# A change to a kernel

A Trainium2 kernel in raw Bass. Each change is traced through the code before it is run; then its result is given, and at the end why.

## The inputs

From the reference program:

~~~python
kernel_name = 'mk_macaron_d2_jaxref_r8_6c8524'
~~~

The reference program's inputs, by name, type and shape:

~~~text
L0_attn_x: float32 [2, 512, 512]
L0_attn_w_attn: float32 [1536, 512]
L0_attn_w_proj: float32 [512, 512]
L0_attn_adapter_wte: float32 [10, 512]
L0_attn_gating: float32 [1]
L0_ffn_W: float32 [512, 512]
L0_ffn_b: float32 [512]
L0_ffn_A: float32 [512, 32]
L0_ffn_Bmat: float32 [32, 512]
L0_ffn_LiMEs: float32 [8, 32]
L1_attn_wq: float32 [4096, 512]
L1_attn_wk: float32 [1024, 512]
L1_attn_wv: float32 [1024, 512]
L1_attn_wo: float32 [512, 4096]
L1_ffn_gate_w: float32 [16, 512]
L1_ffn_w_gate_up: float32 [16, 256, 512]
L1_ffn_w_down: float32 [16, 512, 128]
L1_ffn_shared_w_gate_up: float32 [1024, 512]
L1_ffn_shared_w_down: float32 [512, 512]
~~~

## The kernel

This version passes the check below. Parts that the changes do not touch are left out, as marked.

~~~python
from contextlib import ExitStack
import numpy as np
import concourse.bass as bass
from concourse import mybir
F32 = mybir.dt.float32
F32R = mybir.dt.float32r
BF16 = mybir.dt.bfloat16
U32 = mybir.dt.uint32
ALU = mybir.AluOpType
ACT = mybir.ActivationFunctionType
AX = mybir.AxisListType.X
RMAX = bass.bass_isa.ReduceOp.max
P = 128
B, T, C = 2, 512, 512
NT = B * T // P
TB = T // P
KC = C // P
H0, HD0, AK = 32, 16, 10
GH = P // HD0
NG0 = H0 // GH
PAIRS = GH // 2
# ... lines 22 to 38 left out
    def sb(self, name, shape, dt=F32):
        return self.ctx.enter_context(self.nc.sbuf_tensor(f"{self.name}_{name}", shape, dt))
    def ps(self, name, shape, dt=F32):
        return self.ctx.enter_context(self.nc.psum_tensor(f"{self.name}_{name}", shape, dt))
    def sem(self, name):
        Stage.used.append(self.nc.alloc_semaphore(f"{self.name}_{name}"))
        return Stage.used[-1]
def wait(eng, sem, count):
    if not (isinstance(count, int) and count <= 0):
        eng.wait_ge(sem, count)
# ... lines 49 to 57 left out
def spread(ap, shape):
    return ap.unsqueeze(len(shape) - 1).broadcast_to(shape)
# ... lines 60 to 125 left out
def lime_ffn_stage(nc, env, dram, name):
    x, xhi, xlo, ident = env["x"], env["xhi"], env["xlo"], env["ident"]
    with ExitStack() as ctx:
# ... lines 129 to 134 left out
        peak, peaks, scale = s.sb("peak", [P, 4]), s.sb("peaks", [P, 4]), s.sb("scale", [P, 2])
# ... lines 136 to 289 left out
def moe_stage(nc, env, dram, name):
    x, xhi, xlo, ident = env["x"], env["xhi"], env["xlo"], env["ident"]
    NC = KC * 2 * MI + C
    with ExitStack() as ctx:
# ... lines 294 to 319 left out
        with nc.Block() as block:
            @block.sync
            def _(sp):
# ... lines 323 to 326 left out
                with sp.Fori(0, last_pair) as i:
                    for slot in range(2):
                        wait(sp, wlo_ready[slot], i + 1)
                        sp.dma_start(raw[slot][:, :], dram["moe_w"][bass.ds(2 * i + 2 + slot, 1), :, :].rearrange("a p n -> p (a n)")).then_inc(loaded[slot], 16)
# ... lines 331 to 361 left out
            def _(act):
                def split_hi(slot, n, downs):
                    wait(act, loaded[slot], 16 * n + 16)
                    wait(act, down_ready, downs)
                    act.activation(whi[slot][:, :], raw[slot][:, :], ACT.Copy).then_inc(whi_ready[slot], 1)
                def body(i):
                    last = isinstance(i, int) and i == last_pair
                    for j, (slot, half) in enumerate(STEPS):
# ... lines 370 to 374 left out
                        act.activation(ahi[half][:, :], prod[half][:, :], ACT.Copy).then_inc(ahi_ready, 1)
# ... lines 376 to 382 left out
            def _(pool):
                def split_lo(slot, n):
                    wait(pool, whi_ready[slot], n + 1)
                    pool.tensor_tensor(wlo[slot][:, :], raw[slot][:, :], whi[slot][:, :], ALU.subtract).then_inc(wlo_ready[slot], 1)
# ... lines 387 to 390 left out
            def _(dve):
                def body(i):
                    def add(j):
                        slot, half = STEPS[j]
                        for t in range(TB):
# ... lines 396 to 398 left out
                            dve.scalar_tensor_tensor(out=x[:, tile, :], in0=down[t][:, :],
                                                     scalar=comb[:, tile, bass.ds(2 * i + slot, 1)], in1=x[:, tile, :],
                                                     op0=ALU.mult, op1=ALU.add).then_inc(added[t], 1)
                    for j, (slot, half) in enumerate(STEPS):
# ... lines 403 to 405 left out
                        dve.tensor_tensor(prod[half][:, :], sil[half][:, :], up[half][:, :], ALU.mult).then_inc(prod_ready[half], 1)
                        wait(dve, ahi_ready, 4 * i + j + 1)
                        dve.tensor_tensor(alo[half][:, :], prod[half][:, :], ahi[half][:, :], ALU.subtract).then_inc(alo_ready, 1)
# ... lines 409 to 412 left out
def router_stage(nc, env, dram, name, comb):
    xhi, xlo, ident = env["xhi"], env["xlo"], env["ident"]
    with ExitStack() as ctx:
# ... lines 416 to 421 left out
        one, two = s.sb("one", [P, NT, E1]), s.sb("two", [P, NT, E1])
        mx, sm, rs = s.sb("mx", [P, NT]), s.sb("sm", [P, NT]), s.sb("rs", [P, NT])
        top, at, atf = s.sb("top", [P, NT, 8]), s.sb("at", [P, NT, 8], U32), s.sb("atf", [P, NT, 8])
# ... lines 425 to 430 left out
        with nc.Block() as block:
# ... lines 432 to 451 left out
            def _(act):
                act.wait_ge(loaded, 32)
                act.activation(ghi[:, :, :], gw[:, :, :], ACT.Copy).then_inc(ghi_ready, 1)
                act.wait_ge(logit_ready, 1)
                act.activation(ex[:, :, :], lg[:, :, :], ACT.Exp).then_inc(exp_ready, 1)
            @block.vector
            def _(dve):
# ... lines 459 to 466 left out
                dve.tensor_tensor(glo[:, :, :], gw[:, :, :], ghi[:, :, :], ALU.subtract).then_inc(glo_ready, 1)
# ... lines 468 to 472 left out
                dve.tensor_tensor(lg[:, :, :], lp[:, :, :], spread(mx[:, :], [P, NT, E1]), ALU.subtract).then_inc(logit_ready, 1)
# ... lines 474 to 481 left out
                for t in range(NT):
                    dve.max_index(at[:, t, :], top[:, t, :], pr[:, t, :]).then_inc(route, 1)
# ... lines 484 to 495 left out
def gqa_stage(nc, env, dram, name):
    x, xhi, xlo, ident = env["x"], env["xhi"], env["xlo"], env["ident"]
    SCALE = float(D1) ** -0.5
    NU = B * G1
    with ExitStack() as ctx:
# ... lines 501 to 528 left out
        pthi_ready, ptlo_ready, out_ready = s.sem("pthi_ready"), s.sem("ptlo_ready"), s.sem("out_ready")
        ohi_ready, olo_ready = s.sem("ohi_ready"), s.sem("olo_ready")
# ... lines 531 to 535 left out
        def final(g):
            return isinstance(g, int) and g == LAST
# ... lines 538 to 543 left out
        def out_tile(u):
            at = (u - 5) % NU
            return at // TB, at % TB
        with nc.Block() as block:
            @block.sync
            def _(sp):
                for k in ("kv", "q", "o"):
                    sp.dma_start(raw[k][:, :], dram["gqa_" + k][0]).then_inc(loaded[k], 16)
                with sp.Fori(0, LAST) as g:
                    for k in ("kv", "q", "o"):
                        wait(sp, wlo_ready[k], pieces[k] * (g + 1))
                        sp.dma_start(raw[k][:, :], dram["gqa_" + k][bass.ds(g + 1, 1), :, :].rearrange("a p n -> p (a n)")).then_inc(loaded[k], 16)
            @block.tensor
            def _(pe):
# ... lines 558 to 576 left out
                def q_part(g, u, k):
                    b, head = divmod(u, G1)
                    if k == 0:
                        wait(pe, qlo_ready, NU * g + u)
# ... lines 581 to 586 left out
                def scores(g, u, t):
                    b, n = u // G1, 4 * u + t
                    if t == 0:
                        wait(pe, qlo_ready, NU * g + u + 1)
# ... lines 591 to 602 left out
                def values(g, u):
                    b = u // G1
                    wait(pe, ptlo_ready, QT * g + 4 * u + 4)
                    wait(pe, olo_ready, NU * g + u - 1)
                    if u % G1 == 0:
                        wait(pe, vlo_ready, 2 * g + b + 1)
                    for k in range(TB):
                        last = three_passes(pe, outp[u % 2][:, :], col(vhi, b * TB + k), col(vlo, b * TB + k),
                                            pthi[:, k, :], ptlo[:, k, :], k == 0, k == TB - 1)
                    last.then_inc(out_ready, 1)
                def out_projection(g, u):
                    b, t = out_tile(u)
                    of = g if u >= 5 else g - 1
                    wait(pe, olo_ready, NU * of + G1 * (b + 1))
# ... lines 617 to 686 left out
            def _(act):
                def split_hi(k, n, piece=0):
                    wait(act, loaded[k], 16 * n + 16)
                    w = parts[k] // pieces[k]
                    act.activation(col(whi[k], piece, w), col(raw[k], piece, w), ACT.Copy).then_inc(whi_ready[k], 1)
                def q_hi(g, u):
                    wait(act, q_ready, NU * g + u + 1)
                    act.activation(qhi[u % 2][:, :], qbank[:, :], ACT.Copy, scale=SCALE).then_inc(qhi_ready, 1)
                def k_hi(n, half):
                    wait(act, k_ready, n)
                    act.activation(col(khi, half, T), sbank[:, :], ACT.Copy).then_inc(khi_ready, 1)
                def v_copy(n):
                    wait(act, v_ready, n)
                    act.activation(vt[:, :], sbank[:, :], ACT.Copy).then_inc(v_copied, 1)
                def v_hi(n, half):
                    wait(act, vt_ready, n)
                    act.activation(col(vhi, half, T), sbank[:, :], ACT.Copy).then_inc(vhi_ready, 1)
                def turned_hi(g, u, t):
                    wait(act, turned_ready, QT * g + 4 * u + t + 1)
                    act.activation(pthi[:, :, t * P:(t + 1) * P], turned[t % 2][:, :].rearrange("p (k q) -> p k q", k=TB),
                                   ACT.Copy).then_inc(pthi_ready, 1)
                def out_hi(g, u):
                    wait(act, out_ready, NU * g + u + 1)
                    act.activation(ohi[:, u, :], outp[u % 2][:, :], ACT.Copy).then_inc(ohi_ready, 1)
# ... lines 711 to 761 left out
            def _(pool):
                def split_lo(k, n, piece=0):
                    wait(pool, whi_ready[k], pieces[k] * n + piece + 1)
                    w = parts[k] // pieces[k]
                    pool.tensor_tensor(col(wlo[k], piece, w), col(raw[k], piece, w), col(whi[k], piece, w),
                                       ALU.subtract).then_inc(wlo_ready[k], 1)
                def body(g):
                    for u in range(NU):
                        for t in range(TB):
                            slot = u % 2 * TB + t
                            wait(pool, rinv_ready, QT * g + 4 * u + t + 1)
                            pool.tensor_tensor(prob[u % 2][:, t, :], prob[u % 2][:, t, :],
                                               rinv[:, slot:slot + 1].broadcast_to([P, T]), ALU.mult).then_inc(norm_ready, 1)
# ... lines 775 to 786 left out
            def _(dve):
                def q_lo(g, u):
                    wait(dve, qhi_ready, NU * g + u + 1)
                    dve.scalar_tensor_tensor(out=qlo[u % 2][:, :], in0=qbank[:, :], scalar=SCALE, in1=qhi[u % 2][:, :],
                                             op0=ALU.mult, op1=ALU.subtract).then_inc(qlo_ready, 1)
                def k_lo(n, half):
                    wait(dve, khi_ready, n)
                    dve.tensor_tensor(col(klo, half, T), sbank[:, :], col(khi, half, T), ALU.subtract).then_inc(klo_ready, 1)
                def v_lo(n, half):
                    wait(dve, vhi_ready, n)
                    dve.tensor_tensor(col(vlo, half, T), sbank[:, :], col(vhi, half, T), ALU.subtract).then_inc(vlo_ready, 1)
                def turned_lo(g, u, t):
                    wait(dve, pthi_ready, QT * g + 4 * u + t + 1)
                    dve.tensor_tensor(ptlo[:, :, t * P:(t + 1) * P], turned[t % 2][:, :].rearrange("p (k q) -> p k q", k=TB),
                                      pthi[:, :, t * P:(t + 1) * P], ALU.subtract).then_inc(ptlo_ready, 1)
                def out_lo(g, u):
                    wait(dve, ohi_ready, NU * g + u + 1)
                    dve.tensor_tensor(olo[:, u, :], outp[u % 2][:, :], ohi[:, u, :], ALU.subtract).then_inc(olo_ready, 1)
# ... lines 805 to 808 left out
                def inverse(g, u, t):
                    slot = u % 2 * TB + t
                    wait(dve, exp_ready, QT * g + 4 * u + t + 1)
                    dve.reciprocal(rinv[:, slot:slot + 1], rsum[:, slot:slot + 1]).then_inc(rinv_ready, 1)
# ... lines 813 to 853 left out
def adapter_attention_stage(nc, env, dram, name):
    with ExitStack() as ctx:
        s = Stage(nc, ctx, name)
        q, k, v = (s.sb(n, [P, NG0 * B, TB, P]) for n in "qkv")
        ak, av = s.sb("ak", [GH * AK, NG0, P]), s.sb("av", [GH * AK, NG0, P])
# ... lines 859 to 861 left out
def qkv_block(nc, env, dram, name, q, k, v, ak, av):
    xhi, xlo = env["xhi"], env["xlo"]
    with ExitStack() as ctx:
# ... lines 865 to 878 left out
        half = HD0 // 2
# ... lines 880 to 882 left out
        with nc.Block() as block:
            @block.sync
            def _(sp):
                for c in range(2):
                    sp.dma_start(raw[c][:, :, :], dram["w_attn"][:, :, c * C:(c + 1) * C]).then_inc(loaded[c], 16)
# ... lines 888 to 890 left out
                sp.dma_start(raw[0][:, :, :], dram["w_attn"][:, :, 2 * C:3 * C]).then_inc(loaded[2], 16)
            @block.tensor
            def _(pe):
                rots = plains = 0
                for c in range(3):
# ... lines 896 to 899 left out
                    for t in range(NT + (c > 0)):
# ... lines 901 to 910 left out
                        else:
                            out, ready = plain[plains % 2], plain_ready
                            out = out[0:GH * AK, :] if adapter else out[:, :]
# ... lines 914 to 921 left out
            def _(act):
                def split(c, wait):
                    act.wait_ge(loaded[c], 16)
                    wait()
                    act.activation(whi[c % 2][:, :, :], raw[c % 2][:, :, :], ACT.Copy).then_inc(whi_ready, 1)
# ... lines 927 to 929 left out
                act.activation(pre_hi[:, :, :], pre[:, :, :], ACT.Copy).then_inc(pre_hi_ready, 1)
                split(2, lambda: act.wait_ge(rot_ready, NT))
                act.wait_ge(plain_ready, 1)
                act.activation(ak[:, :, :], plain[0][0:GH * AK, :].rearrange("p (g f) -> p g f", f=P), ACT.Copy).then_inc(plain_taken, 1)
                for t in range(NT):
                    act.wait_ge(plain_ready, t + 2)
                    act.activation(place(v, t), plain[(t + 1) % 2][:, :].rearrange("p (g f) -> p g f", f=P), ACT.Copy).then_inc(plain_taken, 1)
                act.wait_ge(plain_ready, NT + 2)
                act.activation(av[:, :, :], plain[(NT + 1) % 2][0:GH * AK, :].rearrange("p (g f) -> p g f", f=P), ACT.Copy)
            @block.gpsimd
            def _(pool):
                for n in range(2 * NT):
                    dst, t = (q, k)[n // NT], n % NT
                    pool.wait_ge(turned, 3 * (n + 1))
                    pool.tensor_tensor(place(dst, t), tc[n % 2][:, :, :].rearrange("p (g h) d -> p g (h d)", g=NG0),
                                       ts[n % 2][:, :, :].rearrange("p (g h) d -> p g (h d)", g=NG0), ALU.add).then_inc(summed, 1)
            @block.vector
            def _(dve):
                def split(c):
                    dve.wait_ge(whi_ready, c + 1)
                    dve.tensor_tensor(wlo[c % 2][:, :, :], raw[c % 2][:, :, :], whi[c % 2][:, :, :], ALU.subtract).then_inc(wlo_ready, 1)
# ... lines 951 to 953 left out
                dve.tensor_tensor(pre_lo[:, :, :], pre[:, :, :], pre_hi[:, :, :], ALU.subtract).then_inc(pre_lo_ready, 1)
                for n in range(2 * NT):
                    c, t = divmod(n, NT)
                    tt, bank = t % TB, rot[n % 4][:, :].rearrange("p (h d) -> p h d", d=HD0)
                    if n == NT:
                        split(2)
                    cos = rope[:, 2 * c, tt, :].unsqueeze(1).broadcast_to([P, H0, HD0])
                    sin = rope[:, 2 * c + 1, tt, :].unsqueeze(1).broadcast_to([P, H0, HD0])
# ... lines 962 to 964 left out
                    dve.tensor_tensor(tc[n % 2][:, :, :], bank, cos, ALU.mult).then_inc(turned, 1)
                    dve.tensor_tensor(ts[n % 2][:, :, 0:half], bank[:, :, half:HD0], sin[:, :, 0:half], ALU.mult).then_inc(turned, 1)
                    dve.tensor_tensor(ts[n % 2][:, :, half:HD0], bank[:, :, 0:half], sin[:, :, half:HD0], ALU.mult).then_inc(turned, 1)
def heads_block(nc, env, dram, name, q, k, v, ak, av):
    xhi, xlo, ident = env["xhi"], env["xlo"], env["ident"]
    NU = 2 * NG0 * B
    HU = GH // 2
    SL = 4
    XROW = 3 * HD0
# ... lines 974 to 976 left out
    NAG = TB * GH
    PLACE = [0, 2, 1, 3]
    with ExitStack() as ctx:
        s = Stage(nc, ctx, name)
        qe = [s.sb(f"qe{n}", [P, TB, 2, SL, HD0], F32R) for n in range(2)]
        ke = [s.sb(f"ke{n}", [P, TB, 2, SL, HD0], F32R) for n in range(2)]
        qt, kt = (s.sb(n, [P, 8, T], F32R) for n in ("qt", "kt"))
        slab_at = [4 * sum(WIDE[:kn]) for kn in range(TB)]
        slabs = s.sb("slabs", [P, 4 * sum(WIDE)])
        vz = [s.sb(f"vz{n}", [P, TB, GH, 32]) for n in range(2)]
        akt, akt_all = s.sb("akt", [P, PAIRS, 2 * AK], F32R), s.sb("akt_all", [P, NG0, PAIRS * 2 * AK], F32R)
        avb = s.sb("avb", [GH * AK, P])
        nmx = [s.sb(f"nmx{n}", [P, 2, TB]) for n in range(2)]
        nsp = [s.sb(f"nsp{n}", [P, 2, 2, TB], F32R) for n in range(2)]
# ... lines 991 to 997 stand in the diff
        dump = [s.sb(f"dump{n}", [P, T]) for n in range(2)]
        pairmask, headmask, gating = s.sb("pairmask", [P, 2 * AK]), s.sb("headmask", [GH * AK, P]), s.sb("gating", [P, 1])
        score = [s.ps(f"score{n}", [P, 512]) for n in range(2)]
        across = [s.ps(f"across{n}", [P, 512]) for n in range(3)]
        outp, prep, misc = s.ps("outp", [P, 512]), s.ps("prep", [P, 512]), s.ps("misc", [P, 512])
        c_loaded, cleared = s.sem("c_loaded"), s.sem("cleared")
        built, turned, copied = s.sem("built"), s.sem("turned"), s.sem("copied")
        score_ready, maxed, split_ready = s.sem("score_ready"), s.sem("maxed"), s.sem("split_ready")
        shift_ready, shift_copied = s.sem("shift_ready"), s.sem("shift_copied")
        shift_loaded = [s.sem(f"shift_loaded{n}") for n in range(2)]
# ... lines 1008 to 1014 stand in the diff
        NCONST = 4
        NCLEAR = 8
        ake = slabs[0:2 * AK, 0:NG0 * GH * SL * HD0].rearrange("p (n s d) -> p n s d", s=SL, d=HD0)
        def slab(kn):
            return slabs[:, slab_at[kn]:slab_at[kn] + 4 * WIDE[kn]].rearrange("p (h w) -> p h w", h=4)
        def rows(i):
            return slice(64 * i, 64 * i + 64)
        class Turn:
            def __init__(self, n):
                self.n = n
            def unit(self, d=0):
                return self.n + d
            def pair(self, d, ab):
                return 2 * (self.n + d) + ab
            def has(self, d=0):
                return 0 <= self.n + d < NU
            def slot(self, d, ab):
                return (self.n + d) % 4 * 2 + ab
            def half(self, d=0):
                return (self.n + d) % 2
            def group(self, d=0):
                return (self.n + d) // 2
            def buf(self, d=0):
                return (self.n + d) // 2 % 2
        def pipeline(turn):
            for n in range(-3, NU + 2):
                turn(Turn(n))
        with nc.Block() as block:
            @block.sync
            def _(sp):
                for tile, src in ((maskrow[:, T - P:T], "causal"), (pairmask[:, :], "pairmask"), (headmask[:, :], "headmask"), (gating[:, :], "gating")):
                    sp.dma_start(tile, dram[src]).then_inc(c_loaded, 16)
                def shift(u, d, ab):
                    m = u.pair(d, ab)
                    wait(sp, shift_copied, m + 1)
                    wait(sp, copied, 2 * m + 2)
                    for n in range(4):
                        at = 64 * (n // 2) + XROW + n % 2
                        sp.dma_start(qt[at:at + 1, u.slot(d, ab), :].bitcast(F32),
# ... lines 1054 to 1058 left out
                pipeline(turn)
            @block.tensor
            def _(pe):
                def turn_pair(u, d, ab, which):
                    m = u.pair(d, ab)
# ... lines 1064 to 1071 stand in the diff
                def scores(u, d, ab, use):
                    m, slot = u.pair(d, ab), u.slot(d, ab)
                    r, bank = rows(use % 2), score[use % 2]
                    if use == 0:
                        wait(pe, copied, 2 * m + 2)
                    wait(pe, maxed, 8 * m + MAXED[use - 2] if use >= 2 else 8 * m - 8 + MAXED[use + 4])
                    for t in ((0, 2), (3,), (1,))[use // 2]:
                        at = P if t == 2 else 0
                        last = pe.matmul(bank[:, at:at + (t + 1) * P], qt[r, slot, t * P:(t + 1) * P], kt[r, slot, 0:(t + 1) * P], start=True, stop=True)
                    last.then_inc(score_ready, 1)
# ... lines 1082 to 1088 stand in the diff
                    if two < 2:
                        wait(pe, shift_loaded[two], 64 * (u.unit() + 1))
                    w = WIDE[kn]
                    for n in range(2):
                        wait(pe, exp_ready, 12 * u.unit() + 2 * two + n - 2)
                        if kn < 2:
                            ab = two % 2
                            pe.matmul(across[(2 * two + n) % 3][:, 0:w], kt[rows(n), u.slot(0, ab), kn * P:(kn + 1) * P],
                                      qt[rows(n), u.slot(0, ab), kn * P:T], start=True, stop=True).then_inc(across_ready, 1)
                    if kn >= 2:
                        for ab in range(2):
                            for n in range(2):
                                last = pe.matmul(across[(2 * two + n) % 3][:, ab * w:ab * w + w], kt[rows(n), u.slot(0, ab), kn * P:(kn + 1) * P],
                                                 qt[rows(n), u.slot(0, ab), kn * P:T], start=True, stop=True)
                                if ab == 1:
                                    last.then_inc(across_ready, 1)
                def values(u, d, kn):
                    wait(pe, kept, 4 * u.unit(d) + kn + 1)
                    if kn == 0:
                        wait(pe, vz_ones, 2)
                        wait(pe, vz_built, u.group(d) + 1)
                        wait(pe, ot_copied, u.unit(d))
                    for h in range(HU):
                        last = pe.matmul(outp[32 * h:32 * h + 32, kn * P:T], vz[u.buf(d)][:, kn, u.half(d) * HU + h, :], slab(kn)[:, PLACE[h], :],
# ... lines 1113 to 1140 stand in the diff
                    last.then_inc(apt_ready, 1)
                def final(u):
                    n = u.group(-3)
                    wait(pe, normed, 2 * n + 2)
                    wait(pe, apt_copied, n + 1)
                    wait(pe, avb_built, n + 1)
                    pe.matmul(misc[:, :], avb[:, :], apt[:, :], start=True, stop=False)
                    for t in range(TB):
                        last = pe.matmul(misc[:, t * P:(t + 1) * P], ytok[:, t, :], ident[:, :], start=False, stop=t == TB - 1)
                    last.then_inc(out_ready, 1)
                def turn(u):
                    for two in range(6):
                        ab, use = ((1, 2 * two) if two < 3 else (0, 2 * two - 6))
                        d = 1 if two < 3 else 2
                        if u.has(d):
                            scores(u, d, ab, use)
                        if u.has():
                            crossed(u, two)
                        if u.has(d):
                            scores(u, d, ab, use + 1)
                        if two == 0:
                            if u.has(2):
# ... lines 1163 to 1195 stand in the diff
                                        ident[0:2 * AK, 0:2 * AK])
                last.then_inc(aket_ready, 1)
                wait(pe, akt_ready, 1)
                wait(pe, cleared, NCLEAR)
                pipeline(turn)
            @block.scalar
            def _(act):
                def turned_copy(u, d, ab, which):
                    m = u.pair(d, ab)
                    wait(act, turned, 2 * m + which + 1)
                    act.activation((qt, kt)[which][:, u.slot(d, ab), :], prep[:, :], ACT.Copy).then_inc(copied, 1)
                def shift_copy(u, ab):
                    m = u.pair(1, ab)
                    wait(act, shift_ready, m + 1)
                    wait(act, shift_loaded[ab], 64 * u.unit(1))
                    act.activation(xrow[ab][:, :], prep[0:16, 0:P], ACT.Copy, scale=-1.0).then_inc(shift_copied, 1)
                def exps(u, two):
                    kn = 0 if two < 2 else 1 if two < 4 else two - 2
                    wait(act, pv_done, 4 * u.unit(-1) + kn + 1)
                    w = WIDE[kn]
                    for n in range(2):
                        use = 2 * two + n
                        wait(act, across_ready, 12 * u.unit() + use + 1)
                        if kn < 2:
                            dst, src = slab(kn)[:, 2 * n + two % 2, :], across[use % 3][:, 0:w]
                        else:
                            dst, src = slab(kn)[:, 2 * n:2 * n + 2, :], across[use % 3][:, 0:2 * w].rearrange("p (h w) -> p h w", h=2)
                        act.activation(dst, src, ACT.Exp).then_inc(exp_ready, 1)
                def out_copy(u):
                    wait(act, pv_done, 4 * u.unit(-1) + 4)
                    wait(act, token_ready, u.unit(-1))
                    act.activation(ot[:, :], outp[:, :], ACT.Copy).then_inc(ot_copied, 1)
                def turn(u):
# ... lines 1229 to 1264 stand in the diff
                    act.activation(ake[:, :, slot, :].bitcast(F32R), src, ACT.Copy).then_inc(ake_step, 1)
                wait(act, akt_ready, 1)
                pipeline(turn)
            @block.gpsimd
            def _(pool):
                def expand(u, d, ab, which):
                    m, n = u.pair(d, ab), u.group(d)
                    h = (u.half(d) * HU + 2 * ab) * HD0
                    src = (q, k)[which][:, bass.ds(n, 1), :, h:h + 2 * HD0].rearrange("p a t (h d) -> p (a t) h d", d=HD0)
                    dst = (qe, ke)[which][ab]
                    wait(pool, turned, 2 * m - 3 + which)
                    for slot in ((0, 2), (0, 1))[which]:
                        pool.tensor_copy(dst[:, :, :, slot, :], src).then_inc(built, 1)
                    wait(pool, built, 6 * m + 3 * which + 1)
                    pool.tensor_tensor(dst[:, :, :, 1 + which, :], src, dst[:, :, :, 0, :].bitcast(F32), ALU.subtract).then_inc(built, 1)
                def split(u, ab):
# ... lines 1281 to 1285 left out
                    pool.tensor_tensor(nsp[ab][:, :, 1, :], nmx[ab][:, :, :], nsp[ab][:, :, 0, :].bitcast(F32), ALU.subtract).then_inc(split_ready, 1)
                def keep(u, d, kn):
                    wait(pool, exp_ready, 12 * u.unit(d) + ENDS[kn])
                    at = slab(kn)[:, :, 0:P]
                    pool.affine_select(at, at, [[0, 4], [1, P]], ALU.is_ge, 0.0, base=0, channel_multiplier=-1).then_inc(kept, 1)
                def value_tiles(u):
                    n = u.group(1)
                    wait(pool, pv_done, 8 * n - 8)
                    wait(pool, vz_ones, 2)
                    pool.tensor_copy(vz[u.buf(1)][:, :, :, 0:HD0], v[:, bass.ds(n, 1), :, :].rearrange("p a t (h d) -> p (a t) h d", d=HD0)).then_inc(vz_built, 1)
                def turn(u):
                    if u.has(-1):
                        keep(u, -1, 3)
                    if u.has(1):
                        split(u, 0)
                    if u.has(2):
                        expand(u, 2, 1, 0)
# ... lines 1303 to 1311 stand in the diff
                        split(u, 1)
                    if u.has(3):
                        expand(u, 3, 0, 0)
                    if u.has():
                        keep(u, 0, 1)
                    if u.has(3):
                        expand(u, 3, 0, 1)
                    if u.has():
                        keep(u, 0, 2)
                    if u.half() and u.has(1):
                        value_tiles(u)
# ... lines 1323 to 1332 stand in the diff
                for a in ke:
                    pool.memset(a[:, :, :, 3, 0:2].bitcast(F32), 1.0).then_inc(cleared, 1)
                for a in ke:
                    pool.memset(a[:, :, :, 3, 2:HD0].bitcast(F32), 0.0).then_inc(cleared, 1)
                pool.memset(ake[:, :, 3, :], 0.0).then_inc(cleared, 1)
                pool.memset(maskrow[:, 0:T - P], 0.0).then_inc(cleared, 1)
                for a in vz:
# ... lines 1340 to 1345 stand in the diff
                def maxes(u, d, ab, use):
                    m = u.pair(d, ab)
                    if use == 0:
                        wait(dve, split_ready, 2 * m - 2)
                    wait(dve, score_ready, 6 * m + use + 1)
                    for n, t in enumerate(((0, 2), (3,), (1,))[use // 2]):
                        at, w = P if t == 2 else 0, (t + 1) * P
                        done = 8 * m + (MAXED[use - 1] if use else 0) + n
                        wait(dve, maxed, done - 1)
# ... lines 1355 to 1387 stand in the diff
                        d = 1 if two < 3 else 2
# ... lines 1389 to 1408 stand in the diff
                dve.tensor_tensor(akt_all[:, :, :].rearrange("p g (a n) -> p (g a) n", n=2 * AK),
                                  misc[:, 0:NG0 * PAIRS * 2 * AK].rearrange("p (a n) -> p a n", n=2 * AK),
                                  pairmask[:, :].unsqueeze(1).broadcast_to([P, NG0 * PAIRS, 2 * AK]), ALU.mult).then_inc(akt_ready, 1)
                pipeline(turn)
def projection_block(nc, env, dram, name):
    x, xhi, xlo = env["x"], env["xhi"], env["xlo"]
    with ExitStack() as ctx:
        s = Stage(nc, ctx, name)
        raw, whi, wlo = s.sb("raw", [P, KC, C]), s.sb("whi", [P, KC, C], F32R), s.sb("wlo", [P, KC, C], F32R)
        bank = [s.ps(f"bank{n}", [P, C]) for n in range(4)]
        loaded, whi_ready, wlo_ready, out_ready, added = (s.sem(n) for n in ("loaded", "whi_ready", "wlo_ready", "out_ready", "added"))
        with nc.Block() as block:
# ... lines 1421 to 1424 left out
            def _(act):
                act.wait_ge(loaded, 16)
                act.activation(whi[:, :, :], raw[:, :, :], ACT.Copy).then_inc(whi_ready, 1)
            @block.tensor
            def _(pe):
                pe.wait_ge(wlo_ready, 1)
                for t in range(NT):
                    if t >= 4:
                        pe.wait_ge(added, t - 3)
                    tok = slice(t * P, (t + 1) * P)
# ... lines 1435 to 1437 left out
                    last.then_inc(out_ready, 1)
            @block.vector
            def _(dve):
                dve.wait_ge(whi_ready, 1)
                dve.tensor_tensor(wlo[:, :, :], raw[:, :, :], whi[:, :, :], ALU.subtract).then_inc(wlo_ready, 1)
                for t in range(NT):
                    dve.wait_ge(out_ready, t + 1)
# ... lines 1445 to 1454 left out
def macaron_kernel(nc, dram, out, stages=None):
    with ExitStack() as ctx:
        s = Stage(nc, ctx, "all")
        env = {"x": s.sb("x", [P, NT, C]), "ident": s.sb("ident", [P, P]),
# ... lines 1459 to 1468 left out
def constants():
    f = np.float32
    causal = np.where(np.arange(P)[None, :] <= np.arange(P)[:, None], f(0), f(-3e38)).astype(f)
    theta = (f(1) / f(10000.0) ** (np.arange(0, HD0, 2, dtype=f) / f(HD0))).astype(f)
    angle = np.outer(np.arange(T, dtype=f), theta).astype(f)
    angle = np.concatenate([angle, angle], 1).astype(np.float64)
    sign = np.where(np.arange(HD0) < HD0 // 2, -1.0, 1.0)
    cos, sin = np.cos(angle), np.sin(angle) * sign
    rope = np.stack([cos * 0.25, sin * 0.25, cos, sin]).astype(f).reshape(4, TB, P, HD0).transpose(2, 0, 1, 3)
    rows = np.arange(P)[:, None]
    return {
# ... lines 1480 to 1485 left out
        "pairmask": (rows // 64 == np.arange(2 * AK)[None, :] // AK).astype(f),
        "headmask": (np.arange(GH * AK)[:, None] // AK == np.arange(P)[None, :] // HD0).astype(f),
# ... lines 1488 to 1523 left out
~~~

## The check

Each version is built for the chip and then run in the instruction-level simulator with its race detector on. The run must end, and the outputs must be finite and agree with the reference within bounds. A version can fail by a data race, a semaphore race, a deadlock, NaN or inf, wrong values, a read of memory that it has not written, or a refusal by the build. The simulator fills memory that was never written with NaN and refuses most reads of bytes that still belong to an earlier tile.

## Change 1, to the kernel above

~~~diff
--- before.py
+++ after.py
@@ -991,7 +991,8 @@
         xrow = [s.sb(f"xrow{n}", [16, P], F32R) for n in range(2)]
         ot, ytok = s.sb("ot", [P, T]), s.sb("ytok", [P, TB, P])
         rinv = s.sb("rinv", [P, TB * HU])
-        amax, asum, ainv, ginv = (s.sb(n, [P, NAG]) for n in ("amax", "asum", "ainv", "ginv"))
+        amax, asum, ainv = (s.sb(n, [P, NAG]) for n in ("amax", "asum", "ainv"))
+        gatemask = s.sb("gatemask", [GH * AK, P])
         asub, aprob = (s.sb(n, [P, NAG, AK]) for n in ("asub", "aprob"))
         apt = s.sb("apt", [GH * AK, T])
         maskrow = s.sb("maskrow", [P, T])
@@ -1008,7 +1009,8 @@
         across_ready, exp_ready, kept, pv_done = s.sem("across_ready"), s.sem("exp_ready"), s.sem("kept"), s.sem("pv_done")
         vz_ones, vz_built, ot_copied, token_ready, inverted, normed = (s.sem(n) for n in ("vz_ones", "vz_built", "ot_copied", "token_ready", "inverted", "normed"))
         ake_step, aket_ready, akt_ready, akt_built, avb_built = (s.sem(n) for n in ("ake_step", "aket_ready", "akt_ready", "akt_built", "avb_built"))
-        ascore_ready, astep, asub_ready, aexp_ready, ginv_ready = (s.sem(n) for n in ("ascore_ready", "astep", "asub_ready", "aexp_ready", "ginv_ready"))
+        ascore_ready, astep, asub_ready, aexp_ready, inverse_ready = (s.sem(n) for n in ("ascore_ready", "astep", "asub_ready", "aexp_ready", "inverse_ready"))
+        gated = s.sem("gated")
         aprob_ready, apt_ready, apt_copied = s.sem("aprob_ready"), s.sem("apt_ready"), s.sem("apt_copied")
         out_ready, ohi_ready, olo_ready = s.sem("out_ready"), s.sem("ohi_ready"), s.sem("olo_ready")
         xh, xl = (a[:, :, :].rearrange("p k n -> p (k n)") for a in (xhi, xlo))
@@ -1064,8 +1066,8 @@
                     src = (qe, ke)[which][ab]
                     wait(pe, built, 6 * m + 3 + 3 * which)
                     wait(pe, copied, 2 * m + which)
-                    if which == 1:
-                        wait(pe, shift_copied, m - 1)
+                    if which == 0:
+                        wait(pe, shift_copied, m - 2)
                     for t in range(TB):
                         last = pe.transpose(prep[:, t * P:(t + 1) * P], src[:, t, :, :, :].rearrange("p h s d -> p (h s d)").bitcast(F32), ident[:, :])
                     last.then_inc(turned, 1)
@@ -1082,7 +1084,7 @@
                 def shift_turn(u, ab):
                     m = u.pair(1, ab)
                     wait(pe, split_ready, 2 * m + 2)
-                    wait(pe, copied, 2 * m + 5 if u.has(2) else 4 * NU)
+                    wait(pe, copied, 2 * m + 6 if u.has(2) else 4 * NU)
                     pe.transpose(prep[0:16, 0:P], nsp[ab][:, :, :, :].rearrange("p i s t -> p (i s t)").bitcast(F32), ident[:, :]).then_inc(shift_ready, 1)
                 def crossed(u, two):
                     kn = 0 if two < 2 else 1 if two < 4 else two - 2
@@ -1113,28 +1115,36 @@
                                          start=kn == 0, stop=kn == TB - 1)
                     last.then_inc(pv_done, 1)
                 def tokens(u):
-                    wait(pe, ot_copied, u.unit(-1) + 1)
-                    if u.half(-1):
-                        wait(pe, apt_copied, u.group(-1) + 1)
+                    n = u.unit(-2)
+                    wait(pe, ot_copied, n + 1)
+                    if u.half():
+                        wait(pe, asub_ready, (n + 3) // 2)
                     else:
-                        wait(pe, asub_ready, u.group(-1) + 1)
+                        wait(pe, ohi_ready, n // 2)
+                        wait(pe, olo_ready, n // 2)
+                    wait(pe, normed, n)
                     for t in range(TB):
                         last = pe.transpose(misc[:, t * P:(t + 1) * P], ot[:, t * P:(t + 1) * P], ident[:, :])
                     last.then_inc(token_ready, 1)
                 def adapter_scores(u):
                     n = u.group()
                     wait(pe, akt_built, n + 1)
-                    wait(pe, ohi_ready, n)
-                    wait(pe, olo_ready, n)
-                    for t in range(TB):
-                        for p in range(PAIRS):
-                            at = t * GH * AK + p * 2 * AK
-                            last = pe.matmul(misc[:, at:at + 2 * AK], qt[:, u.slot(p // 2 - 1, p % 2), t * P:(t + 1) * P], akt[:, p, :], start=True, stop=True)
-                    last.then_inc(ascore_ready, 1)
+                    wait(pe, apt_copied, n)
+                    wait(pe, normed, 2 * n - 1)
+                    for i in range(2):
+                        r = slice(64 * i, 64 * i + XROW)
+                        wait(pe, ascore_ready, 2 * n + i)
+                        for t in range(TB):
+                            for p in range(PAIRS):
+                                at = (t * GH + 2 * p + i) * AK
+                                last = pe.matmul(misc[:, at:at + AK], qt[r, u.slot(p // 2, p % 2), t * P:(t + 1) * P], akt[r, p, i * AK:(i + 1) * AK],
+                                                 start=True, stop=True)
+                        last.then_inc(ascore_ready, 1)
                 def adapter_turn(u):
                     n = u.group(-2)
                     wait(pe, aprob_ready, n + 1)
                     wait(pe, normed, 2 * n + 1)
+                    wait(pe, asub_ready, n + 1)
                     for t in range(TB):
                         last = pe.transpose(misc[0:GH * AK, t * P:(t + 1) * P],
                                             aprob[:, t * GH:(t + 1) * GH, :].rearrange("p h k -> p (h k)"), ident[:, :])
@@ -1163,33 +1173,34 @@
                                 turn_pair(u, 2, 0, 0)
                             if u.has(-1):
                                 values(u, -1, 2)
-                            if u.half() and u.has(-3):
-                                final(u)
+                            if u.has(-2):
+                                tokens(u)
                         if two == 1:
-                            if u.has(1):
-                                shift_turn(u, 0)
+                            if u.has(2):
+                                turn_pair(u, 2, 0, 1)
                             if u.has(-1):
                                 values(u, -1, 3)
-                            if u.has(2):
-                                turn_pair(u, 2, 0, 1)
-                            if not u.half() and u.has(-2):
-                                adapter_turn(u)
-                        if two == 2 and u.half() and u.has():
-                            adapter_scores(u)
+                        if two == 2 and u.has(1):
+                            shift_turn(u, 0)
                         if two == 3:
                             if u.has(2):
                                 turn_pair(u, 2, 1, 0)
                             if u.has():
                                 values(u, 0, 0)
+                            if not u.half() and u.has(-2):
+                                adapter_turn(u)
+                            if u.half() and u.has(-3):
+                                final(u)
                         if two == 4:
+                            if u.has(2):
+                                turn_pair(u, 2, 1, 1)
+                            if not u.half() and u.has():
+                                adapter_scores(u)
+                        if two == 5:
                             if u.has(1):
                                 shift_turn(u, 1)
-                            if u.has(-1):
-                                tokens(u)
-                            if u.has(2):
-                                turn_pair(u, 2, 1, 1)
-                        if two == 5 and u.has():
-                            values(u, 0, 1)
+                            if u.has():
+                                values(u, 0, 1)
                 wait(pe, ake_step, 4)
                 for n in range(NG0 * PAIRS):
                     last = pe.transpose(misc[:, n * 2 * AK:(n + 1) * 2 * AK], ake[:, 2 * n:2 * n + 2, :, :].rearrange("p n s d -> p (n s d)"),
@@ -1229,36 +1240,36 @@
                     for two in range(6):
                         if u.has():
                             exps(u, two)
-                        if two == 0 and u.has(2):
-                            turned_copy(u, 2, 0, 0)
-                        if two == 1:
-                            if u.half() and u.has(-3):
-                                n = u.group(-3)
-                                wait(act, out_ready, n + 1)
-                                act.activation(xh[:, bass.ds(n * T, T)], misc[:, :], ACT.Copy).then_inc(ohi_ready, 1)
-                            if u.has(1):
-                                shift_copy(u, 0)
+                        if two == 0:
                             if u.has(2):
-                                turned_copy(u, 2, 0, 1)
+                                turned_copy(u, 2, 0, 0)
+                            if u.half() and u.has():
+                                n = u.group()
+                                wait(act, asub_ready, n + 1)
+                                act.activation(asub[:, :, :], asub[:, :, :], ACT.Exp, scale=float(HD0 ** 0.5 / C ** 0.5)).then_inc(aexp_ready, 1)
+                        if two == 1 and u.has(2):
+                            turned_copy(u, 2, 0, 1)
                         if two == 2:
                             if u.has(-1):
                                 out_copy(u)
+                            if u.has(1):
+                                shift_copy(u, 0)
+                        if two == 3:
+                            if u.has(2):
+                                turned_copy(u, 2, 1, 0)
                             if not u.half() and u.has(-2):
                                 n = u.group(-2)
                                 wait(act, apt_ready, n + 1)
                                 wait(act, out_ready, n)
                                 act.activation(apt[:, :], misc[0:GH * AK, :], ACT.Copy).then_inc(apt_copied, 1)
-                        if two == 3 and u.has(2):
-                            turned_copy(u, 2, 1, 0)
-                        if two == 4:
-                            if u.has(1):
-                                shift_copy(u, 1)
-                            if u.has(2):
-                                turned_copy(u, 2, 1, 1)
-                            if u.half() and u.has():
-                                n = u.group()
-                                wait(act, asub_ready, n + 1)
-                                act.activation(asub[:, :, :], asub[:, :, :], ACT.Exp, scale=float(HD0 ** 0.5 / C ** 0.5)).then_inc(aexp_ready, 1)
+                            if u.half() and u.has(-3):
+                                n = u.group(-3)
+                                wait(act, out_ready, n + 1)
+                                act.activation(xh[:, bass.ds(n * T, T)], misc[:, :], ACT.Copy).then_inc(ohi_ready, 1)
+                        if two == 4 and u.has(2):
+                            turned_copy(u, 2, 1, 1)
+                        if two == 5 and u.has(1):
+                            shift_copy(u, 1)
                 src = ak[0:2 * AK, :, :].rearrange("p g (h d) -> p (g h) d", d=HD0)
                 wait(act, cleared, NCLEAR)
                 for slot in (0, 1):
@@ -1303,9 +1314,9 @@
                         expand(u, 2, 1, 1)
                     if not u.half() and u.has(-2):
                         n = u.group(-2)
-                        wait(pool, ginv_ready, n + 1)
+                        wait(pool, inverse_ready, n + 1)
                         wait(pool, apt_ready, n)
-                        pool.tensor_tensor(aprob[:, :, :], asub[:, :, :], spread(ginv[:, :], [P, NAG, AK]), ALU.mult).then_inc(aprob_ready, 1)
+                        pool.tensor_tensor(aprob[:, :, :], asub[:, :, :], spread(ainv[:, :], [P, NAG, AK]), ALU.mult).then_inc(aprob_ready, 1)
                     if u.has():
                         keep(u, 0, 0)
                     if u.has(1):
@@ -1323,10 +1334,10 @@
                     if u.half() and u.has():
                         n = u.group()
                         wait(pool, out_ready, n)
-                        pool.tensor_tensor(avb[:, :], av[:, bass.ds(n // B, 1), :].rearrange("p a f -> p (a f)"), headmask[:, :], ALU.mult).then_inc(avb_built, 1)
+                        pool.tensor_tensor(avb[:, :], av[:, bass.ds(n // B, 1), :].rearrange("p a f -> p (a f)"), gatemask[:, :], ALU.mult).then_inc(avb_built, 1)
                     if not u.half() and u.has():
                         n = u.group()
-                        wait(pool, ascore_ready, n)
+                        wait(pool, ascore_ready, 2 * n)
                         pool.tensor_copy(akt[:, :, :].rearrange("p a n -> p (a n)"), akt_all[:, bass.ds(n // B, 1), :].rearrange("p a n -> p (a n)")).then_inc(akt_built, 1)
                 for a in qe:
                     pool.memset(a[:, :, :, 3, :].bitcast(F32), 0.0).then_inc(cleared, 1)
@@ -1340,6 +1351,7 @@
                     pool.memset(a[:, :, :, HD0:32], 1.0).then_inc(vz_ones, 1)
                 wait(pool, c_loaded, 16 * NCONST)
                 wait(pool, akt_ready, 1)
+                wait(pool, gated, 1)
                 pipeline(turn)
             @block.vector
             def _(dve):
@@ -1355,33 +1367,31 @@
                         dve.tensor_tensor_reduce(dump[done % 2][:, 0:w], score[use % 2][:, at:at + w], maskrow[:, T - w:T], 1.0, -3e38, ALU.add, ALU.max,
                                                  nmx[ab][:, use % 2, t:t + 1]).then_inc(maxed, 1)
                 def norm(u):
-                    U = u.unit(-1)
+                    n, half = u.unit(-2), u.half()
                     grp = misc[:, :].rearrange("p (n c) -> p n c", c=32)
-                    wait(dve, token_ready, U + 1)
+                    wait(dve, token_ready, n + 1)
                     dve.reciprocal(rinv[:, :], grp[:, :, HD0]).then_inc(inverted, 1)
-                    wait(dve, inverted, U + 1)
-                    if not u.half(-1):
-                        wait(dve, out_ready, u.group(-1))
-                    dst = ytok[:, :, u.half(-1) * 64:u.half(-1) * 64 + 64].rearrange("p t (h d) -> p t h d", d=HD0)
+                    wait(dve, inverted, n + 1)
+                    if not half:
+                        wait(dve, out_ready, n // 2)
+                    dst = ytok[:, :, half * 64:half * 64 + 64].rearrange("p t (h d) -> p t h d", d=HD0)
                     dve.tensor_tensor(dst, grp[:, :, 0:HD0].rearrange("p (t h) d -> p t h d", h=HU),
                                       rinv[:, :].rearrange("p (t h) -> p t h", h=HU).unsqueeze(3).broadcast_to([P, TB, HU, HD0]), ALU.mult).then_inc(normed, 1)
                 def adapter_softmax(u):
                     n = u.group()
                     grp = misc[:, 0:NAG * AK].rearrange("p (n k) -> p n k", k=AK)
-                    wait(dve, ascore_ready, n + 1)
+                    wait(dve, ascore_ready, 2 * n + 2)
                     dve.tensor_reduce(amax[:, :], grp, AX, ALU.max).then_inc(astep, 1)
-                    wait(dve, astep, 3 * n + 1)
+                    wait(dve, astep, 2 * n + 1)
                     wait(dve, aprob_ready, n)
                     dve.tensor_tensor(asub[:, :, :], grp, spread(amax[:, :], [P, NAG, AK]), ALU.subtract).then_inc(asub_ready, 1)
                 def adapter_inverse(u):
                     n = u.group()
                     wait(dve, aexp_ready, n + 1)
                     dve.tensor_reduce(asum[:, :], asub[:, :, :], AX, ALU.add).then_inc(astep, 1)
-                    wait(dve, astep, 3 * n + 2)
-                    dve.reciprocal(ainv[:, :], asum[:, :]).then_inc(astep, 1)
-                    wait(dve, astep, 3 * n + 3)
+                    wait(dve, astep, 2 * n + 2)
                     wait(dve, aprob_ready, n)
-                    dve.tensor_scalar(ginv[:, :], ainv[:, :], gating[:, 0:1], None, ALU.mult).then_inc(ginv_ready, 1)
+                    dve.reciprocal(ainv[:, :], asum[:, :]).then_inc(inverse_ready, 1)
                 def turn(u):
                     for two in range(6):
                         ab, use = ((1, 2 * two) if two < 3 else (0, 2 * two - 6))
@@ -1389,20 +1399,21 @@
                         if u.has(d):
                             maxes(u, d, ab, use)
                             maxes(u, d, ab, use + 1)
-                        if two == 1 and u.half() and u.has(-3):
-                            n = u.group(-3)
-                            wait(dve, out_ready, n + 1)
-                            wait(dve, ohi_ready, n + 1)
-                            dve.tensor_tensor(xl[:, bass.ds(n * T, T)], misc[:, :], xh[:, bass.ds(n * T, T)], ALU.subtract).then_inc(olo_ready, 1)
-                        if two == 3 and u.half() and u.has():
-                            adapter_softmax(u)
+                        if two == 2 and u.has(-2):
+                            norm(u)
+                        if two == 4 and u.half() and u.has():
+                            adapter_inverse(u)
                         if two == 5:
-                            if u.has(-1):
-                                norm(u)
-                            if u.half() and u.has():
-                                adapter_inverse(u)
+                            if not u.half() and u.has():
+                                adapter_softmax(u)
+                            if u.half() and u.has(-3):
+                                n = u.group(-3)
+                                wait(dve, out_ready, n + 1)
+                                wait(dve, ohi_ready, n + 1)
+                                dve.tensor_tensor(xl[:, bass.ds(n * T, T)], misc[:, :], xh[:, bass.ds(n * T, T)], ALU.subtract).then_inc(olo_ready, 1)
                 src = ak[0:2 * AK, :, :].rearrange("p g (h d) -> p (g h) d", d=HD0)
                 wait(dve, c_loaded, 16 * NCONST)
+                dve.tensor_scalar(gatemask[:, :], headmask[:, :], gating[0:GH * AK, 0:1], None, ALU.mult).then_inc(gated, 1)
                 wait(dve, ake_step, 2)
                 dve.tensor_tensor(ake[:, :, 2, :].bitcast(F32R), src, ake[:, :, 0, :], ALU.subtract).then_inc(ake_step, 2)
                 wait(dve, aket_ready, 1)
~~~

### Trace

1. Hunks in order.
 - SBUF: `ginv` goes, `gatemask` [80, 128] comes.
 - Semaphores: `ginv_ready` becomes `inverse_ready`; `gated` is added.
 - `turn_pair`: the `shift_copied` wait moves to `which == 0`, count `m - 2` (bank `prep`).
 - `shift_turn`: `copied` count becomes `2 * m + 6`.
 - `tokens`: unit(-1) becomes unit(-2), with new waits on `asub_ready`, `ohi_ready`, `olo_ready`, `normed` (bank `misc`).
 - `adapter_scores`: two passes over row halves, two `ascore_ready` increments per group. `adapter_turn`: one more `asub_ready` wait.
 - Tensor and scalar `turn`: new order of blocks. Pool: `ainv`, `gatemask`, `ascore_ready` at `2 * n`, wait on `gated`.
 - Vector: `norm` on unit(-2), `astep` two per group, softmax on even turns, inverse on odd turns, `gatemask` built in the prologue.

2. Sizes. `GH = 128 // 16 = 8`, `NG0 = 32 // 8 = 4`, `PAIRS = 4`, `B = 2`, so `NU = 2 * 4 * 2 = 16`, with 8 groups. `range(-3, NU + 2)` runs turns -3 to 17.

3. Does the `prep` bank stay ordered? In turn 0 the tensor engine runs turn_pair of pair 4 (`which` 0 and 1), shift_turn of pair 2, turn_pair of pair 5, shift_turn of pair 3. Pair 4 waits `shift_copied` 2, which covers pairs 0 and 1, whose shifts ran in turn -1. Pair 5 waits 3, which covers pair 2. Shift of pair 2 waits `copied` 10, which is pairs 0 to 4 complete; shift of pair 3 waits 12, pairs 0 to 5. In turns without unit(2) the count is 64 = 4 * 16, the full total. The scalar order (copy, copy, shift copy, copy, copy, shift copy) matches. Closed.

4. Is `gatemask` written before it is read? It is [80, 128], from `headmask` [80, 128] and `gating[0:GH * AK, 0:1]` [80, 1], all in SBUF, after `wait(dve, c_loaded, 16 * NCONST)`. Pool has `wait(pool, gated, 1)` before its pipeline. The gate now multiplies `av` instead of the reciprocal, the same product up to rounding. `ainv` is rewritten only after `wait(dve, aprob_ready, n)`. Closed.

5. Do the new adapter matmuls cover the right data? Rows are 0:48 and 64:112, since `XROW` is 48. `pairmask` makes the first ten columns of `akt` live only on rows 0-63 and the next ten only on rows 64-127. Column `at = (t * GH + 2 * p + i) * AK` equals the former base plus `i * AK`. The shift rows start at 64 * half + 48 and are not read. The Trainium skill's PSUM page says that writes from different row tiles may not meet in one bank; here the second half waits `ascore_ready` `2 * n + 1`, so the first has completed. Slots `u.slot(p // 2, p % 2)` hold units u and u+1; shift_turn in the same turn has already waited for their copies. Softmax waits `2 * n + 2`. Closed.

6. Ownership of `misc` in an even turn u = 2g: tokens of unit u-2, norm, adapter_turn of group g-1, scalar copy to `apt`, adapter_scores of group g, softmax. Adapter_turn waits `normed` `2 * (g - 1) + 1` = u-1, so the norm of unit u-2 is done. Scores wait `apt_copied` g, which includes group g-1. Does tokens in turn 2 overwrite scores of group 0 before softmax reads them? There its `ohi_ready`, `olo_ready` and `normed` counts are all 0. But `ot_copied` 1 comes from `out_copy` in turn 1 at `two == 2`, after the scalar queue passed `wait(act, asub_ready, 1)` at `two == 0`. Closed through that wait.

7. `misc` in an odd turn: tokens of unit u-2 follows the softmax of the preceding turn, then norm, then final of group (u-3)//2, then the high and low copies. The next even tokens waits `ohi_ready` and `olo_ready` at `n // 2`: turn 4 has n = 2, count 1, final of group 0 ran in turn 3. Ordered.

8. The odd-turn wait needs counting to the end: `if u.half(): wait(pe, asub_ready, (n + 3) // 2)` with n = u-2. Increments come from `adapter_softmax`, called under `if not u.half() and u.has()`, one per call.
 - Turn 3: n = 1, wait 2. Softmaxes in turns 0 and 2 give 2. Met.
 - Turn 9: n = 7, wait 5. Turns 0, 2, 4, 6, 8 give 5. Met.
 - Turn 15: n = 13, wait 8. Turns 0 to 14 give 8. Met.
 - Turn 17: n = 15, wait 18 // 2 = 9. Turn 16 has no unit, since `0 <= 16 < 16` is false, so the count stays 8.

9. Is tokens really called in turn 17, and is the wait real? The call is guarded by `if u.has(-2)`; 15 < 16 is true and `17 % 2` is 1. `wait` drops only an integer count at or below 0, so `wait_ge(asub_ready, 9)` is issued. The only printed increment of `asub_ready` is the one at the end of `adapter_softmax`, by one. No softmax is left: turn 17 is odd and has no unit. The semaphore stops at 8.

10. Consequences: the tensor queue stops in turn 17 before the transpose for unit 15. `token_ready` stays at 15, while the vector engine's `norm` in turn 17 waits for 16. Final of group 7 never issues, so `out_ready` stays at 7 and the scalar engine waits for 8. None of these can raise `asub_ready`.

11. Remaining places. `avb` is rebuilt on pool after `out_ready` n, and final waits `avb_built` n+1. `akt` is rewritten after `ascore_ready` `2 * n`. `akt_built` is posted late in pool's even turn, behind `keep(u, 0, 2)`, whose exps depend on crossed at `two == 4`; the tensor queue issues that before adapter_scores, so no earlier cycle appears. `ytok` for a new group waits `out_ready` `n // 2`. The body of `split` on pool is left out in part, and the diff does not touch it.

12. Weighing: the orderings traced for `prep`, `misc`, `qt`, `akt` and `apt` hold. The last odd tokens demands a ninth softmax where eight exist, on every schedule. The forecast is a hang in turn 17 of the heads block, the tensor engine waiting on `asub_ready` for 9 with the value at 8.

Verdict before the run: it deadlocks (chance of passing: 2 in 100).

### Result

The version deadlocked.

~~~text
DeadlockException: Deadlock detected!
simulate(): machine quiescent with 8 timeline(s) still parked — deadlock:
  The program has branches, so an instruction said to be still to come may never run.
  Core 0: PE is stuck at I-3867 (EventSemaphore, just before kernel.py:1127): st1b_asub_ready (Sem187) is 8 and must be >= 9. Everything found on this core that adds to it has run; DVE I-6264 (TensorTensor, kernel.py:1387) is the last in program order.
  Core 0: SP is stuck at I-6301 (EventSemaphore, just before kernel.py:1434): barrier_Pool_Activation_PE_DVE_SP_release (Sem97) is 0 and must be >= 1. PL I-6304 (EventSemaphore) would add 4, but comes 1 instruction after I-6303, where PL is stuck; 13 more instructions would add to it.
  Core 0: PL is stuck at I-6303 (EventSemaphore, just after kernel.py:1319): barrier_Pool_Activation_PE_DVE_SP_gather (Sem96) is 1 and must be >= 4. SP I-6446 (Drain, just after kernel.py:1434) would add 1, but comes 4 instructions after I-6301, where SP is stuck; 54 more instructions would add to it.
  Core 0: ACT is stuck at I-4683 (Activation, kernel.py:1268): st1b_out_ready (Sem194) is 7 and must be >= 8. PE I-3879 (Matmult, kernel.py:1159) would add 1, but comes 10 instructions after I-3867, where PE is stuck.
  Core 0: DVE is stuck at I-6283 (Reciprocal, kernel.py:1373): st1b_token_ready (Sem177) is 15 and must be >= 16. PE I-3871 (Matmult, kernel.py:1127) would add 1, but comes 4 ins
~~~

## Trying a fix

Step 8 found it: PE at I-3867 in `tokens` is the message's wait for 9, and 8 is the full total of softmaxes. In turn 17 the last reader of `misc` is instead the `apt` copy of group 7, so `apt_copied` 8 is the wait needed.

~~~diff
--- before.py
+++ after.py
@@ -1119,5 +1119,8 @@
                     wait(pe, ot_copied, n + 1)
                     if u.half():
-                        wait(pe, asub_ready, (n + 3) // 2)
+                        if u.has(-1):
+                            wait(pe, asub_ready, (n + 3) // 2)
+                        else:
+                            wait(pe, apt_copied, n // 2 + 1)
                     else:
                         wait(pe, ohi_ready, n // 2)
~~~

Turn 17 has no unit 16, so it waits for `apt_copied` 15 // 2 + 1 = 8, raised by the scalar copy of group 7 in turn 16. That copy needs only `adapter_turn`, issued earlier. Odd turns 3 to 15 keep their counts. `token_ready` then reaches 16 and final of group 7 can issue. A second fault behind the hang, in the last group or the projection, is the remaining risk; the printed tail counts fit. Chance of passing: 90 in 100.

The patched version passed the check.

The run confirms that the last `tokens` is no longer held and that nothing behind it fails; the patched version was not run on a chip. The patch cures the fault: the turn without a softmax takes its order from the copy that does run. The forecast's "That copy needs only `adapter_turn`" is false: `wait(act, out_ready, n)` stands before it too, met by the final in turn 15. No part of the change is given up.

## Why change 1 failed

In every turn that waits, the count has to be one that the increments reach. Moving `tokens` to `u.unit(-2)` left the `asub_ready` counts of the odd turns 3 to 15 as they were, for the group of the turn before, but added a call in turn 17, where no such group exists. In the old kernel `u.group(-1) + 1` named a real group, at most 8, and unit 15 waited on `apt_copied`.

A chip would hang too: the code's count cannot be met, and the Trainium skill's page on debugging hangs lists unsatisfiable semaphore waits as a cause.

The trace in hindsight. The trace's forecast was right. Step 8 decided it by carrying the count to turn 17, and step 9 confirmed that the wait is really issued.

Step 1 lists the `asub_ready` wait of `tokens` among the new ones, which is false: the old `tokens` waited for the same counts in its odd turns.

Step 7 is false at the last turn: "tokens of unit u-2 follows the softmax of the preceding turn". Turn 16 has no softmax; step 8 shows this, but the trace does not return to `misc`. Step 12's "orderings traced for" `misc` "hold" inherits the gap: in turn 17 only the unmet wait for 9 kept PE from overwriting the bank while ACT copies it to `apt`. `ot_copied` 16 is posted before that copy, and no scores in turn 16 wait for it. The patched version closes this with its `apt_copied` wait.

Step 11's order for `akt_built` leans on the unprinted `ENDS`. PE reaching turn 17 settles that it does not block.

To carry over. When a pipeline stage is moved one turn later, evaluate each of its semaphore counts in the drain turns against the total number of increments. Then check which ordering was inherited from a stage that no longer runs there.
